# A change to a kernel

A Trainium2 kernel in raw Bass. Each change is traced through the code before it is run; then its result is given, and at the end why.

## The inputs

From the reference program:

~~~python
kernel_name = 'mk_conv_preact_d4_conv_nhwc768_r4_c496a2'
~~~

The reference program's inputs, by name, type and shape:

~~~text
x: float32 [16, 14, 14, 192]
L0_conv_Wx: float32 [576, 192]
L0_conv_bx: float32 [576]
L0_conv_Wh: float32 [576, 192]
L0_conv_bh: float32 [576]
L0_conv_Wp: float32 [192, 192]
L1_conv_qkv_w: float32 [192, 576]
L1_conv_qkv_b: float32 [576]
L1_conv_proj_w: float32 [192, 192]
L1_conv_proj_b: float32 [192]
L1_conv_rel_pos_h: float32 [31, 16]
L1_conv_rel_pos_w: float32 [31, 16]
L2_conv_gate_w: float32 [8, 192]
L2_conv_fc1_w: float32 [8, 512, 192]
L2_conv_fc1_b: float32 [8, 512]
L2_conv_fc2_w: float32 [8, 192, 512]
L2_conv_fc2_b: float32 [8, 192]
L2_conv_w1_w: float32 [512, 192]
L2_conv_w1_b: float32 [512]
L2_conv_w3_w: float32 [512, 192]
L2_conv_w3_b: float32 [512]
L2_conv_w2_w: float32 [192, 512]
L2_conv_w2_b: float32 [192]
L3_conv_qkv_w: float32 [576, 192]
L3_conv_qkv_b: float32 [576]
L3_conv_proj_w: float32 [192, 192]
L3_conv_proj_b: float32 [192]
L3_conv_rel_pos_h: float32 [27, 16]
L3_conv_rel_pos_w: float32 [27, 16]
~~~

## The kernel

This version passes the check below. Parts that the changes do not touch are left out, as marked.

~~~python
import numpy as np
import concourse.bass as bass
from concourse import mybir
from contextlib import ExitStack
f32, f32r = mybir.dt.float32, mybir.dt.float32r
bf16, fp16 = mybir.dt.bfloat16, mybir.dt.float16
ALU = mybir.AluOpType
ACT = mybir.ActivationFunctionType
AXIS = mybir.AxisListType
B, H, W, C = 16, 14, 14, 192
T = H * W
N = B * T
CP, CB = 96, 2
HEADS, HD = 12, 16
PAIRS = HEADS // 2
# ... lines 16 to 18 left out
TB = 2 * T
NT = N // TB
TH = T // 2
# ... lines 22 to 35 left out
    def sb(self, name, shape, dt=f32):
        return self.stack.enter_context(self.nc.sbuf_tensor(f"{self.tag}_{name}", shape, dt))
    def ps(self, name, banks=1):
        return self.stack.enter_context(self.nc.psum_tensor(f"{self.tag}_{name}", [128, banks, 512], f32))
    def sem(self, name):
        self.sems.append(self.nc.alloc_semaphore(f"{self.tag}_{name}"))
        return self.sems[-1]
class GroupNorm:
    CHUNK = 4
    def __init__(self, s, x, xh, xl, place=None, in_psum=None, moments=None, taken=None, avg=None, loads=True):
# ... lines 46 to 93 left out
    def load_x(self, sp, x_dram, chunks=None):
# ... lines 95 to 155 left out
        cols = slice(b * T, (b + 1) * T)
# ... lines 157 to 186 left out
    def scalar(self, act, var_sums, between=None):
# ... lines 188 to 194 left out
        for b in range(B):
            if self.moments is not None and b % self.CHUNK == 0:
                act.wait_ge(self.x_chunk[b // self.CHUNK], 16 * CB)
            for k in range(CB):
                cols = slice(b * T, (b + 1) * T)
                act.activation(self.xh[:CP, k, cols], self.x(k, cols), ACT.Identity, scale=self.rstd[:, k, b:b + 1],
                               bias=self.shift[:, k, b:b + 1]).then_inc(self.xh_ready, 1)
# ... lines 202 to 207 left out
    def tile(self, dve, x, n, added):
        dve.wait_ge(added, 2 * n + 2)
        for b in (2 * n, 2 * n + 1):
            for k, width in enumerate(self.widths):
                dve.bn_stats(self.stats[:width, k, b, :], x(k, slice(b * T, (b + 1) * T))).then_inc(self.chan, 1)
        dve.wait_ge(self.chan, 4 * n + 4)
        for b in (2 * n, 2 * n + 1):
            for k, width in enumerate(self.widths):
                dve.bn_aggr(self.moments[:width, k, b, :], self.stats[:width, k, b, :]).then_inc(self.ready, 1)
# ... lines 217 to 223 left out
        last = pe.matmul(out, w(k), x(k), start=start and n == 0, stop=stop and n == len(terms) - 1)
    return last
def gru_inputs(nc, x_in, group_avg, x_sb, xh, xl, wx_dram, gates_in, cand_in, ahead):
    ROWS_X = CP + 2
    with Scope(nc, "gi") as s:
# ... lines 229 to 232 left out
        ps = s.ps("ps", 4)
# ... lines 234 to 244 left out
        with nc.Block() as block:
# ... lines 246 to 262 left out
            def _(pe):
# ... lines 264 to 266 left out
                for n in range(NT):
                    norm.await_images(pe, 2 * n + 2)
                    cols = slice(n * TB, (n + 1) * TB)
                    for j in range(6):
# ... lines 271 to 277 left out
                        for k in range(CB):
                            rows = CP if k else ROWS_X
# ... lines 280 to 289 left out
                def tile(n):
                    for j in range(4):
                        g = n * 4 + j
                        act.wait_ge(summed, n * 6 + j + 1)
                        act.activation(part(n, j, 0), view(ps[:, (n * 6 + j) % 4, :TB]), ACT.Copy, scale=HSCALE).then_inc(p0, 1)
                        if g >= 1:
                            middle(g - 1)
# ... lines 297 to 304 left out
                def tile(n):
                    for j in range(4):
                        g = n * 4 + j
                        dve.wait_ge(p0, g + 1)
                        if g >= 3:
                            dve.wait_ge(p2, g - 2)
                        dve.scalar_tensor_tensor(view(rest[:, g % 3, :]), view(ps[:, (n * 6 + j) % 4, :TB]), HSCALE, part(n, j, 0),
                                                 ALU.mult, ALU.subtract).then_inc(r1, 1)
                    for j in range(4, 6):
                        dve.wait_ge(summed, n * 6 + j + 1)
                        dve.tensor_copy(cand_in[:, :, j - 4, 2 * n:2 * n + 2], view(ps[:, (n * 6 + j) % 4, :TB])).then_inc(cand_ready, 1)
# ... lines 316 to 318 left out
def gru(nc, gates_in, cand_in, state, w, bhn, ident32, wo_dram, wo, ahead):
    with Scope(nc, "gru") as s:
# ... lines 321 to 330 left out
        reset, keep, rn, cand, tn, kept = (s.sb(n, [128, 2, 2 * B]) for n in names)
# ... lines 332 to 337 left out
        wo_in, wo_padded, wo_high, wo_low = (s.sem(n) for n in ("wo_in", "wo_padded", "wo_high", "wo_low"))
# ... lines 339 to 349 left out
        with nc.Block() as block:
# ... lines 351 to 465 left out
            def _(pool):
# ... lines 467 to 471 left out
                for t in range(T):
# ... lines 473 to 478 left out
                    pool.tensor_tensor(hp[:, 1 - b, KEPT_LOW, :], kept[:, b, :], hp[:, 1 - b, KEPT_HIGH, :], ALU.subtract).then_inc(kept_low, 1)
# ... lines 480 to 492 left out
def gru_out(nc, state, wo, x_sb, x_dram, stored, moments, w_raw, w_parts, xh):
    PARTS = 3
    with Scope(nc, "go") as s:
# ... lines 496 to 498 left out
        ps = s.ps("ps", 4)
        high, low, summed, added = (s.sem(n) for n in ("high", "low", "summed", "added"))
# ... lines 501 to 506 left out
        with nc.Block() as block:
            @block.sync
            def _(sp):
                for n in range(NT):
                    sp.wait_ge(added, 2 * n + 2)
# ... lines 512 to 524 left out
            def _(pe):
                for n in range(NT):
                    pe.wait_ge(low, n + 1)
                    for m in range(CB):
                        i = 2 * n + m
                        if i >= 4:
                            pe.wait_ge(added, i - 3)
# ... lines 532 to 534 left out
            def _(pool):
                for n in range(NT):
# ... lines 537 to 539 left out
                    pool.tensor_tensor(part(sl, n), whole(n), part(sh, n).bitcast(f32), ALU.subtract).then_inc(low, 1)
                pool.wait_ge(w_high, 2)
                pool.tensor_tensor(wl[:, :, :, :], w_raw[0][:, :, :, :], wh[:, :, :, :].bitcast(f32), ALU.subtract).then_inc(w_low, 1)
                pool.tensor_tensor(wvl[:, :, :], w_raw[1][:, :, :], wvh[:, :, :].bitcast(f32), ALU.subtract).then_inc(w_low, 1)
            @block.vector
            def _(dve):
# ... lines 546 to 548 left out
                for n in range(NT):
                    for m in range(CB):
# ... lines 551 to 553 left out
                        dve.scalar_tensor_tensor(x, ps[:CP, i % 4, :TB], 1.0 / HSCALE, x, ALU.mult, ALU.add).then_inc(added, 1)
# ... lines 555 to 557 left out
def gru_layer(nc, ins, x_in, y_out, x_sb, x_stored, moments, ahead):
    with Scope(nc, "l0") as s:
# ... lines 560 to 568 left out
        with Scope(nc, "l0s") as s2:
            state = s2.sb("state", [128, T + 1, 2, B])
            wo = [s2.sb(n, [128, 2, CB, CP], f32r) for n in ("wo_high", "wo_low")]
# ... lines 572 to 580 left out
CHUNKS = ((0, 128), (128, 64))
# ... lines 582 to 595 left out
QUADS = HEADS // 4
ROWS = 106
Q_ROWS, REL_ROWS = 2, 50
AT_REL = 4 * N
AT_W = AT_REL + 2 * 28 * 56
AT_WO = AT_W + 2 * (QUADS * CB * 128 + CB * C)
AT_Q = AT_WO + 2 * QUADS * C
AT_K, AT_V = AT_Q + 2 * N, AT_Q + 4 * N
AT_AVG = AT_V + 1728
AT_AVERAGES = AT_REL
VW = HD + 1
AT_QKA = AT_V + 2 * B * HEADS * VW
AT_QKB = AT_QKA + 2 * N
AT_VS = AT_QKB + 2 * N
ATTENTION = AT_VS + T + TH
class Ahead:
# ... lines 612 to 617 left out
    def weights(self):
        at, parts = AT_W, []
        for dims in ((QUADS, CB, 128), (CB, C)):
            for part in range(2):
                parts.append(self.place(at, *dims, dt=f32r))
                at += int(np.prod(dims))
# ... lines 624 to 633 stand in the diff
    EIGHT = B // 2 * T // 2
    PARTS = 4
    EACH = B // PARTS
    with Scope(nc, tag) as s:
        arena = Arena(nc, s, f"{tag}_arena", ATTENTION)
        padded = ahead.get("xh") if ahead else None
        xh, xl = arena.place(0, CB, N, dt=f32r) if padded is None else padded, arena.place(2 * N, CB, N, dt=f32r)
        p32 = arena.place(0, 4, 2, TB)
        rel_tiles = arena.place(2 * N, N, dt=f32r)
        o_stage = [arena.place(at + half * (N // 2), N // 2) for at in (N, 3 * N, AT_QKB) for half in range(2)]
        o_full = [arena.place(at, N) for at in (2 * N, AT_QKB + N)]
        x_raw, q = arena.place(AT_Q, CB, N) if x_here is None else x_here, arena.place(AT_Q, 2, N, dt=f32r)
        rel_h0, rel_w0 = arena.place(AT_Q, N, dt=f32r), arena.place(AT_Q + N, N, dt=f32r)
        k = arena.place(AT_K, 2, N, dt=f32r)
        v = arena.place(AT_V, 2 * B, HEADS, VW)
        qk_a, qk_b = arena.place(AT_QKA, 2, N, dt=f32r), arena.place(AT_QKB, 2, N, dt=f32r)
        w_raw, at = [], AT_QKB
# ... lines 651 to 653 left out
        xy = arena.place(AT_QKA, CB, N)
        spread = arena.place(AT_W, 2, EIGHT)
        wo = arena.place(AT_WO, 2, CB, CP)
        rh, rl = arena.place(AT_REL, 28, 56, dt=f32r), arena.place(AT_REL + 28 * 56, 28, 56, dt=f32r)
        at = AT_W
# ... lines 659 to 664 left out
        w_split[:len(w_ahead)] = w_ahead
        wh, wl, wvh, wvl = w_split
        const, small = arena.place(AT_VS, T + TH), s.sb("small", [128, CB + 1])
# ... lines 668 to 674 stand in the diff
                         avg=ahead["avg"] if ahead else None, loads=x_here is None)
        mean_sums, var_sums, source_sums = ps[:CP, 0, :CB * B], ps[:CP, 1, :CB * B], ps[:, 2, :2 * B]
        if kept is not None:
            tile_stats = arena.place(AT_V, CB, B, 6)
            new_moments = Moments(s, kept, tile_stats, (CP, CP))
        ident_ready, q_padded, pad_ready, row_ready = s.sem("ident_ready"), s.sem("q_padded"), s.sem("pad_ready"), s.sem("row_ready")
        wo_in, filled, weights_in, rel_in, const_in, x_in_again = s.sem("pick_in"), s.sem("filled"), s.sem("weights_in"), s.sem("rel_in"), s.sem("const_in"), s.sem("x_in_again")
# ... lines 682 to 687 left out
        quarter_in = [s.sem(f"quarter{n}_in") for n in range(PARTS)]
        s_summed, mx_ready, mh_ready, ml_ready = (s.sem(n) for n in "s_summed mx_ready mh_ready ml_ready".split())
        x_ready, x_copied, t_summed, p_ready = (s.sem(n) for n in "x_ready x_copied t_summed p_ready".split())
# ... lines 691 to 697 stand in the diff
        def rel_tile(r):
            quad, j = divmod(r, REL)
            return (rel_h0, rel_w0)[j // 7] if quad == 0 else rel_tiles
# ... lines 701 to 705 left out
        def rel_bank(r):
            return REL0_BANK + r % 2 if r < REL else R_BANK
        def rel_sums(r):
            return ps[:56, rel_bank(r), :448].rearrange("p (u b w) -> p u b w", u=2, b=B)
        rel_of_step = {2 * B * quad + at: REL * (quad + 1) + j for quad in range(QUADS - 1) for j, at in enumerate(REL_STEPS)}
# ... lines 711 to 715 left out
        def last_order(item, value):
            for n in range(2 * NT - 3):
                item(NT + 3 + n)
# ... lines 719 to 724 stand in the diff
                if ahead is None or x_here is not None:
                    sp.dma_start(const[:, :], ins["attention_const"]).then_inc(const_in, 16)
                def load_weights():
# ... lines 728 to 731 left out
                if ahead is not None:
                    if x_here is None:
# ... lines 734 to 736 left out
                    if x_here is None:
                        norm.load_x(sp, x_in, (2, 3))
                elif given is None:
# ... lines 740 to 747 left out
                sp.dma_start(wo[:, :, :, :], ins[tag + "_wo"]).then_inc(wo_in, 16)
                def store_qk(quad, half, terms=range(5)):
                    sp.wait_ge(item_low, NT * quad + 4 * half + 4)
                    cols = slice(half * N // 2, (half + 1) * N // 2)
                    for n in terms:
                        rows, term, part = ((slice(0, 128), 0, 0), (slice(0, 64), 1, 1), (slice(64, 128), 1, 0),
                                            (slice(0, 64), 2, 0), (slice(64, 128), 2, 1))[n]
                        sp.dma_start(qk_dram[quad, rows, term, cols].bitcast(f32), qk_of(quad)[rows, part, cols].bitcast(f32)).then_inc(qk_stored[quad], 16)
# ... lines 756 to 760 left out
                def load(p, part, piece):
                    quad, at = divmod(p, 2)
                    cols = slice(part * EACH * T, (part + 1) * EACH * T)
                    if piece == 0:
                        if p == 0:
                            sp.wait_ge(filled, 2)
                        else:
                            sp.wait_ge(t_summed, B * (p - 1) + EACH * (part + 1))
# ... lines 769 to 775 left out
                    dst, row, src = ((q, Q_ROWS, qk[0]), (k, Q_ROWS, qk[1]), (q, REL_ROWS, rel), (q, 0, k[ROWS:ROWS + 2]))[piece]
                    rows = 2 if piece == 3 else src.shape[0]
                    sp.dma_start(dst[row:row + rows, :, cols].bitcast(f32), src[:, :, cols].bitcast(f32)).then_inc(quarter_in[part], 16)
                def eighth(h):
                    return o_stage[h // 2][:, h % 2 * EIGHT:(h % 2 + 1) * EIGHT]
                def store_sums(h):
                    sp.wait_ge(o_kept, 4 * h + 4)
                    sp.dma_start(sums_dram[h].rearrange("(j n) -> j n", j=4), o_stage[h // 2][HD:128:32, h % 2 * EIGHT:(h % 2 + 1) * EIGHT]).then_inc(sums_stored, 16)
                def load_sums(h):
# ... lines 785 to 788 left out
                def store_reciprocals(h):
                    sp.wait_ge(rec_ready, h + 1)
                    sp.dma_start(rec_dram[h].rearrange("(c n) -> c n", n=32), sums[:, :]).then_inc(rec_stored, 16)
                def load_spread(h):
                    sp.wait_ge(rec_stored, 16 * (h + 1))
                    if h < 2:
                        sp.wait_ge(spread_zero, 1)
                    else:
                        sp.wait_ge(divided, h - 1)
                    for j in range(4):
                        row = rec_dram[h].rearrange("(j n) -> j n", j=4)[j:j + 1, :].to_broadcast([HD, EIGHT])
                        sp.dma_start(spread[32 * j:32 * j + HD, h % 2, :], row).then_inc(spread_in[h % 2], 16)
                def pack(h):
                    p, half = divmod(h, 2)
                    if h == 0:
                        sp.wait_ge(rel_stored, 64 * QUADS)
                    sp.wait_ge(divided, h + 1)
# ... lines 806 to 813 stand in the diff
                    if i < IMAGES and p + 1 < PAIRS and part >= 0:
                        load(p + 1, part, piece)
                    if i < IMAGES and p > 0 and part < 0:
                        load(p, (b + B - EACH - 1) // LOADS, (b + B - EACH - 1) % LOADS)
                    if i % 5 == 3 and i < 50:
                        store_qk(2, i // 25, [i // 5 % 5])
# ... lines 820 to 838 stand in the diff
                store_rel(0, 0)
                store_rel(0, 1)
                if x_stored is not None:
                    sp.wait_ge(x_stored, 16 * NT)
                for part in range(PARTS):
                    for piece in range(LOADS):
                        load(0, part, piece)
                for half in range(2):
# ... lines 847 to 863 stand in the diff
                    sp.wait_ge(extra_in, 16 * len(extra))
            @block.gpsimd
            def _(pool):
                if padded is None:
# ... lines 868 to 872 left out
                for head in range(2):
                    pool.tensor_copy(k[:, head, :].rearrange("p (b t) -> p b t", b=B),
# ... lines 875 to 881 left out
                pool.memset(v[:TH, :, :, HD:], 1.0).then_inc(ones_ready, 1)
                pool.wait_ge(item_summed, QUADS * NT)
                pool.memset(spread[:, :, :], 0.0).then_inc(spread_zero, 1)
                for h in range(2 * PAIRS):
                    o = o_stage[h // 2][:, h % 2 * EIGHT:(h % 2 + 1) * EIGHT]
                    pool.wait_ge(spread_in[h % 2], 64 * (h // 2 + 1))
                    pool.wait_ge(o_kept, 4 * h + 4)
                    pool.wait_ge(sums_stored, 16 * (h + 1))
                    pool.tensor_tensor(o, o, spread[:, h % 2, :], ALU.mult).then_inc(divided, 1)
            @block.tensor
            def _(pe):
                def item(c):
                    quad, n = divmod(c, NT)
                    cols = slice(n * TB, (n + 1) * TB)
# ... lines 896 to 904 left out
                def value(i):
                    if i >= 2:
                        pe.wait_ge(v_ready, i - 1)
                    tok = slice(i * TH, (i + 1) * TH)
# ... lines 909 to 929 left out
                        last = pe.matmul(out, rh[:, n, :], line(low), start=False, stop=True)
                    last.then_inc(rel_summed, 1)
                def logits_by_query(g):
# ... lines 933 to 945 stand in the diff
                    pe.wait_ge(ml_ready, g + 1)
# ... lines 947 to 964 stand in the diff
                    p, c = divmod(n, B // 2)
                    if n == 0:
                        pe.wait_ge(ones_ready, 1)
                        pe.wait_ge(o_cleared, 1)
                    pe.wait_ge(p_ready, 2 * n + 2)
                    if n >= 1:
                        pe.wait_ge(o_kept, n)
                    for keys in range(2):
                        for j in range(4):
                            e, head = divmod(j, 2)
                            out = ps[32 * j:32 * j + VW, O_BANK, :T]
                            values = v[:TH, 2 * (2 * c + e) + keys, 2 * p + head, :]
                            last = pe.matmul(out, values, p32[:TH, (2 * n + e) % 4, head, keys * T:keys * T + T], start=keys == 0, stop=keys == 1)
                    last.then_inc(o_summed, 1)
                if given is None:
# ... lines 980 to 985 left out
                if padded is None:
# ... lines 987 to 997 left out
                pe.wait_ge(v_ready, 2 * B)
                pe.wait_ge(rel_low, REL)
                pe.wait_ge(ident_ready, 1)
# ... lines 1001 to 1025 stand in the diff
                    quad, n = divmod(c, NT)
                    if c == NT:
                        norm.await_images(act, B)
                        act.wait_ge(rl_ready, 1)
# ... lines 1030 to 1036 left out
                def value(i):
                    act.wait_ge(v_summed, i + 1)
                    act.activation(v[:TH, i, :, :HD], ps[:TH, V_BANK + i % 2, :C].rearrange("p (h d) -> p h d", h=HEADS), ACT.Copy).then_inc(v_ready, 1)
                def rel(r):
                    if r == 0:
                        norm.await_images(act, B)
                        if x_stored is not None:
# ... lines 1044 to 1053 left out
                def constants():
                    act.wait_ge(const_in, 16)
                    act.activation(ones_at[:TH, :], ident[:TH, :], ACT.Copy).then_inc(ident_ready, 1)
                if ahead is None:
                    constants()
                norm.scalar(act, var_sums, lambda n: first_items(n - 1) if n >= 1 else None)
                first_items(NT - 1)
                if ahead is not None:
# ... lines 1062 to 1079 stand in the diff
            def _(dve):
                def item(c):
                    quad, n = divmod(c, NT)
                    if c == 0 and w_ahead:
# ... lines 1084 to 1086 left out
                    cols = slice(n * TB, (n + 1) * TB)
                    dve.scalar_tensor_tensor(tile[:, 1, cols], ps[:, c % 4, :TB], signs[:, 0:1], tile[:, 0, cols].bitcast(f32),
                                             ALU.mult, ALU.subtract).then_inc(item_low, 1)
                def rel(r):
                    dve.wait_ge(rel_high, r + 1)
                    dve.tensor_tensor(rel_out(r, 64), rel_sums(r), rel_out(r, 0).bitcast(f32), ALU.subtract).then_inc(rel_low, 1)
                def keep_products(n):
                    p, c = divmod(n, B // 2)
                    dve.wait_ge(o_summed, n + 1)
                    if n == 2 * B:
                        dve.wait_ge(qk_stored[1], 160)
                    dve.tensor_copy(o_stage[p][:, c * T:(c + 1) * T], ps[:, O_BANK, :T]).then_inc(o_kept, 1)
                def reciprocals(h):
                    dve.wait_ge(sums_in, 16 * (h + 1))
                    dve.reciprocal(sums[:, :], sums[:, :]).then_inc(rec_ready, 1)
                if given is None:
# ... lines 1103 to 1113 left out
                first_order(rel, item)
                last_order(item, lambda i: None)
                dve.wait_ge(v_ready, 2 * B)
                dve.memset(ps[:, O_BANK, :], 0.0).then_inc(o_cleared, 1)
# ... lines 1118 to 1150 stand in the diff
def route(nc, ins, x_dram, arena, rows_dram, logits, ident, packed, w13, w2s, wh, wl, w2h, w2l, moments, averages, choices):
    CHUNK, SLOTS = 4, 4
    XA, XB, LA, LB = range(4)
    x = arena.place(0, 2, N)
    xn = arena.place(2 * N, 2, 2, T)
    rows = arena.place(2 * N + 4 * T, SLOTS, 2, 128)
    with Scope(nc, "ro") as s:
# ... lines 1158 to 1163 left out
        ps = s.ps("ps", 4)
# ... lines 1165 to 1177 left out
        def image(b):
            return b // 2, slice(b % 2 * T, b % 2 * T + T)
        def part(b, a):
            n, cols = image(b)
            return packed(n, a)[:, cols]
        with nc.Block() as block:
            @block.sync
            def _(sp):
# ... lines 1186 to 1194 left out
                for i in range(HALVES):
# ... lines 1196 to 1199 left out
                    sp.dma_start(rows_dram[i * TH:(i + 1) * TH].rearrange("t (k c) -> t k c", k=2),
                                 rows[:TH, i % SLOTS, :, :]).then_inc(stored[i % SLOTS], 16)
# ... lines 1202 to 1208 left out
            def _(pool):
                def weight_low(n):
                    if n == 0:
                        pool.wait_ge(high_ready, 1)
                        pool.tensor_tensor(wl[:, :, :], w13[:, :, 0], wh[:, :, 0, :].bitcast(f32), ALU.subtract).then_inc(low_ready, 1)
                    if n == 1:
                        pool.wait_ge(high_ready, 2)
                        pool.tensor_tensor(w2l[:, :, :], w2s[:, :, :], w2h[:, :, :].bitcast(f32), ALU.subtract).then_inc(low_ready, 1)
                    if n == 2:
                        pool.tensor_tensor(wh[64:128, :, 1, :], w13[64:128, :, 1], wh[64:128, :, 1, :].bitcast(f32), ALU.subtract).then_inc(low_ready, 1)
                    pool.wait_ge(low_ready, n + 1)
                for b in range(B):
                    pool.wait_ge(xh_ready, 2 * b + 2)
                    pool.wait_ge(xn_ready, 2 * b + 1)
                    pool.tensor_tensor(part(b, LB)[:64], xn[:64, 1, b % 2, :], part(b, XB)[:64].bitcast(f32),
                                       ALU.subtract).then_inc(lb_ready, 1)
# ... lines 1225 to 1257 left out
            def _(act):
# ... lines 1259 to 1261 left out
                act.activation(std[:, :, :].rearrange("p k b -> p (k b)"), var_sums, ACT.Sqrt, bias=eps[:, :]).then_inc(std_ready, 1)
                act.wait_ge(shift_ready, 1)
                for b in range(B + 2):
# ... lines 1265 to 1269 left out
                    if b < B:
                        if b % CHUNK == 0:
                            act.wait_ge(x_in[b // CHUNK], 48)
                        for k, a in ((1, XB), (0, XA)):
                            act.activation(part(b, a), x[:, k, b * T:(b + 1) * T], ACT.Identity, scale=rstd[:, k, b:b + 1],
                                           bias=shift[:, k, b:b + 1]).then_inc(xh_ready, 1)
# ... lines 1276 to 1284 left out
            def _(dve):
# ... lines 1286 to 1289 left out
                dve.tensor_tensor(dev[:, :, :], moments[:CP, :, :, 0], mean_s[:, :, :], ALU.subtract).then_inc(dev_ready, 1)
# ... lines 1291 to 1293 left out
                dve.tensor_tensor(spread[:, :, :], spread[:, :, :], moments[:CP, :, :, 1], ALU.add).then_inc(spread_ready, 1)
# ... lines 1295 to 1344 left out
def mixture(nc, ins, x_dram, y_dram, arena, rows_dram, picked_dram, logits, ident, packed, wh, wl, w2h, w2l, moments, ahead, choices):
    GATHERS, OUTS, LAG = 6, 4, 5
# ... lines 1347 to 1354 left out
    at = AT_SHARED
# ... lines 1356 to 1369 left out
    with Scope(nc, "mx") as s:
        new_moments = Moments(s, moments, s.sb("tile_stats", [128, 2, B, 6]), (128, 64))
# ... lines 1372 to 1385 left out
        over_steps, before = s.sb("over_steps", [128, E, 25]), s.sb("before", [128, E, E])
# ... lines 1387 to 1390 left out
        at = 0
# ... lines 1392 to 1396 left out
        ps = s.ps("ps", 8)
# ... lines 1398 to 1417 left out
        scaled, mixed, y_turned, added, done = (s.sem(n) for n in "scaled mixed y_turned added done".split())
        def down_of(t):
            return ((m, slice(at, at + width), width) for m, (at, width) in enumerate(CHUNKS))
        with nc.Block() as block:
# ... lines 1422 to 1525 left out
            def _(pe):
# ... lines 1527 to 1550 left out
                for t in range(NT):
                    for f in range(FB):
                        i = 4 * t + f
                        rows = slice(f * 128, (f + 1) * 128)
# ... lines 1555 to 1722 left out
            def _(dve):
# ... lines 1724 to 1819 left out
                def finish(t):
                    dve.wait_ge(xt_in[t % 3], 32 * (t // 3 + 1))
                    for m, cols, width in down_of(t):
                        dve.wait_ge(down_summed, 2 * t + m + 1)
                        x = yx[:width, t % 3, m, :]
                        dve.scalar_tensor_tensor(x, ps_d[:width, m, :TB], b2[:width, m:m + 1], x, ALU.add, ALU.add).then_inc(y_ready, 1)
                for i in range(4 * NT + 1):
                    if i < 4 * NT:
# ... lines 1828 to 1832 left out
                        dve.scalar_tensor_tensor(h32[:, i % 2, :], ps_3[:, i % 2, :TB], b13[:, 1, i % 4:i % 4 + 1], gate[:, i % 2, :],
                                                 ALU.add, ALU.mult).then_inc(h32_ready, 1)
                    if i >= 1:
# ... lines 1836 to 1838 left out
                        dve.tensor_tensor(hl[:, t % 2, f, :], h32[:, j % 2, :], hh[:, t % 2, f, :].bitcast(f32),
                                          ALU.subtract).then_inc(hl_ready, 1)
# ... lines 1841 to 1857 left out
                def low(b):
# ... lines 1859 to 1861 left out
                    dve.tensor_tensor(bl[:, b % 2, :128], ps_x[:, b % 2, :128], bh[:, b % 2, :128].bitcast(f32), ALU.subtract).then_inc(bl_ready, 1)
                    dve.tensor_tensor(bl[:64, b % 2, 128:], ps_x[:64, b % 2, 128:], bh[:64, b % 2, 128:].bitcast(f32), ALU.subtract).then_inc(bl_ready, 1)
                low(0)
                for n in range(BLOCKS + 2):
                    if n + 1 < BLOCKS:
                        low(n + 1)
                    if 1 <= n <= BLOCKS:
# ... lines 1869 to 1872 left out
                        dve.tensor_tensor(hgl[:, b % 2, :], ps_h[:, b % 2, :], hgh[:, b % 2, :].bitcast(f32), ALU.subtract).then_inc(hgl_ready, 1)
                    if n >= 2:
# ... lines 1875 to 1879 left out
                        dve.tensor_tensor(yg[:, b % OUTS, :], ps_y[:, b % 2, C:], yl[:, b % 2, :], ALU.add).then_inc(yg_ready, 1)
                dve.wait_ge(xs_in, 32 * NT)
                for n in range(NT):
                    for j in range(GROUP):
# ... lines 1884 to 1886 left out
                        dve.scalar_tensor_tensor(y, y2[:TH, n % 3, j, :], w2[:TH, i:i + 1], y, ALU.mult, ALU.add).then_inc(mixed, 1)
                    if n >= 1:
                        c = n - 1
                        dve.wait_ge(biased, c + 1)
                        for k, (at, width) in enumerate(CHUNKS):
                            x = xs[:width, k, c * TB:(c + 1) * TB]
                            dve.tensor_tensor(x, x, ps[:width, 2 * (c % 2) + k, :TB], ALU.add).then_inc(added, 1)
                    if n >= 2:
                        new_moments.tile(dve, lambda k, cols: xs[:CHUNKS[k][1], k, cols], n - 2, added)
                c = NT - 1
                dve.wait_ge(biased, c + 1)
                for k, (at, width) in enumerate(CHUNKS):
                    x = xs[:width, k, c * TB:(c + 1) * TB]
                    dve.tensor_tensor(x, x, ps[:width, 2 * (c % 2) + k, :TB], ALU.add).then_inc(added, 1)
                for n in (NT - 2, NT - 1):
                    new_moments.tile(dve, lambda k, cols: xs[:CHUNKS[k][1], k, cols], n, added)
def experts_layer(nc, ins, x_in, y_out, scratch, moments, ahead, averages):
    with Scope(nc, "l2") as s:
# ... lines 1905 to 1908 left out
        packed = packed_tile(arena)
# ... lines 1910 to 1913 left out
def build(nc, ins, out):
# ... lines 1915 to 1919 left out
    with Scope(nc, "to") as s:
# ... lines 1921 to 1926 left out
        attention_layer(nc, "l1", ins, scratch["x1"], halves(scratch["x2"]), scratch["qk"], scratch["rel"], scratch["sums"], scratch["rec"],
                        kept=moments, extra=((averages[0], ins["group_avg"]), (averages[1], ins["avg_out128"])), taken=moments[:CP], ahead=ahead, x_here=x_sb, x_stored=x_stored)
# ... lines 1929 to 1932 left out
def selectors():
# ... lines 1934 to 1938 left out
    sel[REL_ROWS:ROWS] = np.stack([h, w, h, w], 1).reshape(4 * H, T)
# ... lines 1940 to 1942 left out
def lay_out_attention(tag, wqkv, bqkv, wo, bo, rel_h, rel_w):
    o = {}
    wqk = np.zeros((128, QUADS, CB, 128), np.float32)
    rows = wqkv[:, :2 * C].reshape(CB, CP, 2, QUADS, 4, HD)
    wqk[:CP] = rows.transpose(1, 3, 0, 2, 4, 5).reshape(CP, QUADS, CB, 128)
    wqk[CP, :, 0] = bqkv[:2 * C].reshape(2, QUADS, 4, HD).transpose(1, 0, 2, 3).reshape(QUADS, 128)
    o["_wqk"] = wqk
    wv = np.zeros((128, CB, C), np.float32)
    wv[:CP] = wqkv[:, 2 * C:].reshape(CB, CP, C).transpose(1, 0, 2)
    wv[CP, 0] = bqkv[2 * C:]
    o["_wv"] = wv
    r = np.zeros((2, 4, HD, H + W, 4, H), np.float32)
    for n in range(H):
        for a, table in ((0, rel_h), (H, rel_w)):
            for head in range(4):
# ... lines 1958 to 1964 stand in the diff
    o["_small"][:, CB] = np.repeat(np.array([1.0, HD ** -0.5], np.float32), 64)
    return {tag + k: v for k, v in o.items()}
def channels(a):
    a = np.asarray(a)
    return np.ascontiguousarray(np.moveaxis(a.reshape(*a.shape[:-1], CB, CP), (-1, -2), (0, 1)))
def twice(a):
    return np.stack([a[..., :128], np.concatenate([a[..., 128:], a[..., 128:]], -1)], -2)
def lay_out_experts(a):
# ... lines 1973 to 1987 left out
    w2 = a["L2_conv_fc2_w"].reshape(E, C, FB, 128).transpose(0, 3, 2, 1).reshape(E, 128, FB * C)
# ... lines 1989 to 1991 left out
    row = np.arange(128)[:, None]
    shared = [np.arange(128), np.arange(BLOCKS), None, (np.arange(E)[None] < np.arange(E)[:, None]).ravel(),
              np.arange(25) * LANES, np.arange(2 * HALVES) + 1, None, None]
    shared[2] = 2 * N + TH + row + LANES * np.arange(BLOCKS)[None]
    shared[6] = row
# ... lines 1997 to 2028 left out
def kernel(**inputs):
# ... lines 2030 to 2033 left out
    ins = {k[3:-5]: nc.dram_tensor(k, v.shape, mybir.dt.from_np(v.dtype), kind="ExternalInput").ap() for k, v in arrays.items()}
# ... lines 2035 to 2038 left out
~~~

## The check

Each version is built for the chip and then run in the instruction-level simulator with its race detector on. The run must end, and the outputs must be finite and agree with the reference within bounds. A version can fail by a data race, a semaphore race, a deadlock, NaN or inf, wrong values, a read of memory that it has not written, or a refusal by the build. The simulator fills memory that was never written with NaN and refuses most reads of bytes that still belong to an earlier tile.

## Change 1, to the kernel above

~~~diff
--- before.py
+++ after.py
@@ -624,10 +624,10 @@
         return parts
 def attention_layer(nc, tag, ins, x_in, y_out, qk_dram, rel_dram, sums_dram, rec_dram, given=None, kept=None, extra=(), taken=None, ahead=None, x_here=None, x_stored=None):
     IMAGES = PAIRS * B
-    LAG = 3
+    LAG = 5
     REL = 14
     REL_STEPS = (1, 2, 3, 4, 5, 6, 7, 11, 12, 13, 14, 15, 16, 17)
-    S_BANK, R_BANK, T_BANK, O_BANK = 0, 2, 3, 7
+    S_BANKS, R_BANK, T_BANK, O_BANK = (0, 3), 2, 5, 7
     REL0_BANK, V_BANK = 4, 6
     EARLY_V = 16
     LOADS = 4
@@ -668,7 +668,7 @@
         sel, ident = const[:, :T], const[:, T:]
         bias, signs = small[:CP, :CB], small[:, CB:]
         sums = s.sb("sums", [TH, 32])
-        mt, ones_at = s.sb("mt", [128, 4, 2], bf16), s.sb("ones_at", [128, TH], bf16)
+        mt, ones_at = s.sb("mt", [128, 2, 4, 2], bf16), s.sb("ones_at", [128, TH], bf16)
         ps = s.ps("ps", 8)
         norm = GroupNorm(s, lambda block, cols: x_raw[:CP, block, cols], xh, xl,
                          place=v[:, EARLY_V:, :, :].rearrange("p i h c -> p (i h c)"), in_psum=ps[:, REL0_BANK:REL0_BANK + 2, :], moments=given, taken=taken,
@@ -691,7 +691,8 @@
         o_cleared, o_summed, o_kept = s.sem("o_cleared"), s.sem("o_summed"), s.sem("o_kept")
         extra_in = s.sem("extra_in")
         sums_stored, sums_in, rec_ready, rec_stored = (s.sem(n) for n in "sums_stored sums_in rec_ready rec_stored".split())
-        spread_zero, spread_in, divided, packed = s.sem("spread_zero"), [s.sem("spread0_in"), s.sem("spread1_in")], s.sem("divided"), [s.sem("packed0"), s.sem("packed1")]
+        spread_zero, spread_in, divided = s.sem("spread_zero"), [s.sem("spread0_in"), s.sem("spread1_in")], s.sem("divided")
+        packed = [[s.sem(f"packed_rows{block}_half{half}") for half in range(2)] for block in range(2)]
         y_summed, added, stored = (s.sem(n) for n in "y_summed added stored".split())
         def qk_of(quad):
             return (qk_a, qk_b, qk_a)[quad]
@@ -719,6 +720,10 @@
                 if n < 8:
                     for i in range(EARLY_V + 2 * n, EARLY_V + 2 * n + 2):
                         value(i)
+        def y_bank(n, m):
+            return 2 * (n % 4) + m
+        def projected_at(n, m):
+            return 4 * (n // 2) + 2 * m + n % 2
         with nc.Block() as block:
             @block.sync
             def _(sp):
@@ -806,8 +811,13 @@
                     for j in range(4):
                         e, head = divmod(j, 2)
                         row = 32 * (p % 4) + HD * head
-                        place = o_full[p // 4][row:row + HD, half * N // 2:(half + 1) * N // 2].rearrange("r (c e t) -> r c e t", c=4, e=2)[:, :, e, :]
-                        sp.dma_start(place, eighth(h)[32 * j:32 * j + HD, :].rearrange("r (c t) -> r c t", c=4)).then_inc(packed[half], 16)
+                        to = o_full[p // 4][:, half * N // 2:(half + 1) * N // 2].rearrange("r (c o e t) -> r c o e t", c=2, o=2, e=2)[:, :, :, e, :]
+                        of = eighth(h)[32 * j:32 * j + HD, :].rearrange("r (c o t) -> r c o t", c=2, o=2)
+                        if p < 4:
+                            sp.dma_start(to[row:row + HD], of).then_inc(packed[0][half], 16)
+                        else:
+                            for odd in range(2):
+                                sp.dma_start(to[64 * odd + row:64 * odd + row + HD, :, odd, :], of[:, :, odd, :]).then_inc(packed[1][half], 16)
                 def main_step(i):
                     p, b = divmod(i, B)
                     part, piece = divmod(b - EACH - 1, LOADS)
@@ -820,19 +830,19 @@
                     if i - 1 in rel_of_step and rel_of_step[i - 1] % 7 == 6:
                         quad, j = divmod(rel_of_step[i - 1], REL)
                         store_rel(quad, j // 7)
-                    n = (i - 2 * B - REL_STEPS[-1] - 2) // 4
-                    if i == 2 * B + REL_STEPS[-1] + 2 + 4 * n and 0 <= n < NT:
+                    n = (i - 5 * B) // 2
+                    if i == 5 * B + 2 * n and 0 <= n < NT:
                         if n == 0:
                             sp.wait_ge(rel_summed, QUADS * REL)
                             sp.wait_ge(qk_stored[2], 160)
                         cols = slice(n * TB, (n + 1) * TB)
                         sp.dma_start(xy[:CP, :, cols], x_in[:, :, cols]).then_inc(x_in_again, 16)
-                    for at, act_on in ((11, store_sums), (13, load_sums), (17, store_reciprocals), (19, load_spread)):
+                    for at, act_on in ((13, store_sums), (15, load_sums), (18, store_reciprocals), (20, load_spread)):
                         if i >= at and (i - at) % 8 == 0 and (i - at) // 8 < 2 * PAIRS - 1:
                             act_on((i - at) // 8)
                     if i >= 54:
                         for h in range(2 * PAIRS - 1):
-                            if i == max(8 * h + 23, 54 + 2 * h):
+                            if i == max(8 * h + 24, 54 + 2 * h) and h < 2 * PAIRS - 2:
                                 pack(h)
                 for half in range(2):
                     store_qk(0, half)
@@ -847,17 +857,17 @@
                     store_qk(1, half)
                 for i in range(IMAGES + LAG + 1):
                     main_step(i)
-                pack(2 * PAIRS - 2)
                 last = 2 * PAIRS - 1
                 store_sums(last)
                 load_sums(last)
+                pack(last - 1)
                 store_reciprocals(last)
                 load_spread(last)
                 pack(last)
                 for place, source in extra:
                     sp.dma_start(place, source).then_inc(extra_in, 16)
                 for m in range(NT):
-                    sp.wait_ge(added, 2 * m + 2)
+                    sp.wait_ge(added, 4 * (m // 2) + 4)
                     sp.dma_start(y_out[:, :, m * TB:(m + 1) * TB], xy[:CP, :, m * TB:(m + 1) * TB]).then_inc(stored, 16)
                 sp.wait_ge(stored, 16 * NT)
                 if extra:
@@ -933,13 +943,13 @@
                     p, b = divmod(g, B)
                     if b % EACH == 0:
                         pe.wait_ge(quarter_in[b // EACH], 16 * LOADS * (p + 1))
-                    if g >= 1:
-                        pe.wait_ge(ml_ready, g)
+                    if g >= 2:
+                        pe.wait_ge(ml_ready, g - 1)
                     keys = slice(b * T, (b + 1) * T)
                     for head in range(2):
                         for half in range(2):
                             queries = slice(b * T + half * TH, b * T + (half + 1) * TH)
-                            last = pe.matmul(ps[:TH, S_BANK + head, half * T:half * T + T], q[:, head, queries], k[:, head, keys],
+                            last = pe.matmul(ps[:TH, S_BANKS[g % 2] + head, half * T:half * T + T], q[:, head, queries], k[:, head, keys],
                                              start=True, stop=True)
                     last.then_inc(s_summed, 1)
                 def maxima_to_rows(g):
@@ -947,18 +957,18 @@
                     if g >= 1:
                         pe.wait_ge(x_copied, g)
                     for n in range(4):
-                        last = pe.matmul(ps[64:66, R_BANK, n * TH:n * TH + TH], mt[:TH, n, :], ones_at[:TH, :], start=True, stop=True)
+                        last = pe.matmul(ps[64:66, R_BANK, n * TH:n * TH + TH], mt[:TH, g % 2, n, :], ones_at[:TH, :], start=True, stop=True)
                     last.then_inc(x_ready, 1)
                 def logits_by_key(g):
                     b = g % B
                     pe.wait_ge(x_copied, g + 1)
-                    if g >= 2:
-                        pe.wait_ge(p_ready, g - 1)
+                    if g >= 1:
+                        pe.wait_ge(p_ready, g)
                     queries = slice(b * T, (b + 1) * T)
                     for head in range(2):
                         for half in range(2):
                             keys = slice(b * T + half * TH, b * T + (half + 1) * TH)
-                            last = pe.matmul(ps[:TH, T_BANK + 2 * (g % 2) + head, half * T:half * T + T], k[:, head, keys],
+                            last = pe.matmul(ps[:TH, T_BANK + head, half * T:half * T + T], k[:, head, keys],
                                              q[:, head, queries], start=True, stop=True)
                     last.then_inc(t_summed, 1)
                 def weigh_values(n):
@@ -1001,25 +1011,35 @@
                 for i in range(IMAGES + LAG):
                     if i < IMAGES:
                         logits_by_query(i)
-                    if 1 <= i <= IMAGES:
-                        maxima_to_rows(i - 1)
+                    if 3 <= i <= IMAGES + 2:
+                        logits_by_key(i - 3)
                     if i in rel_of_step:
                         rel(rel_of_step[i])
                     if i >= LAG and (i - LAG) % 2 == 1:
                         weigh_values((i - LAG) // 2)
                     if 1 <= i <= IMAGES:
-                        logits_by_key(i - 1)
-                pe.wait_ge(wo_in, 16)
-                for n in range(NT):
-                    if n % (NT // 2) == 0:
-                        pe.wait_ge(packed[n // (NT // 2)], 64 * PAIRS)
-                    if n >= 2:
-                        pe.wait_ge(added, 2 * n - 2)
+                        maxima_to_rows(i - 1)
+                def project_first(n):
                     cols = slice(n * TB, (n + 1) * TB)
                     for m in range(CB):
-                        out = ps[:CP, 2 * (n % 2) + m, :TB]
-                        pe.matmul(out, wo[:, 0, m, :], o_full[0][:, cols], start=True, stop=False)
-                        pe.matmul(out, wo[:64, 1, m, :], o_full[1][:64, cols], start=False, stop=True).then_inc(y_summed, 1)
+                        if n >= NT // 2:
+                            pe.wait_ge(added, projected_at(n - NT // 2, m) + 1)
+                        elif 2 * n + m == O_BANK:
+                            pe.wait_ge(o_kept, PAIRS * B // 2)
+                        pe.matmul(ps[:CP, y_bank(n, m), :TB], wo[:, 0, m, :], o_full[0][:, cols], start=True, stop=False)
+                def project_last(n):
+                    for m in range(CB):
+                        for odd in range(2):
+                            rows, cols = slice(64 * odd, 64 * odd + 64), slice((n + odd) * TB, (n + odd + 1) * TB)
+                            pe.matmul(ps[:CP, y_bank(n + odd, m), :TB], wo[rows, 1, m, :], o_full[1][rows, cols], start=False, stop=True).then_inc(y_summed, 1)
+                pe.wait_ge(wo_in, 16)
+                for half in range(2):
+                    pe.wait_ge(packed[0][half], 64 * 4)
+                    for n in range(4 * half, 4 * half + 4):
+                        project_first(n)
+                    pe.wait_ge(packed[1][half], 128 * 2)
+                    for n in range(4 * half, 4 * half + 4, 2):
+                        project_last(n)
             @block.scalar
             def _(act):
                 def item(c):
@@ -1062,18 +1082,17 @@
                     constants()
                 first_order(rel, item)
                 last_order(item, value)
-                for i in range(IMAGES + 2):
+                for i in range(IMAGES + 3):
+                    if i >= 3:
+                        g = i - 3
+                        act.wait_ge(t_summed, g + 1)
+                        if g >= 4 and g % 2 == 0:
+                            act.wait_ge(o_summed, g // 2 - 1)
+                        act.activation(p32[:TH, g % 4, :, :], ps[:TH, T_BANK:T_BANK + 2, :TB], ACT.Exp).then_inc(p_ready, 1)
                     if 1 <= i <= IMAGES:
                         b = (i - 1) % B
                         act.wait_ge(x_ready, i)
                         act.activation(q[0:2, :, b * T:(b + 1) * T], ps[64:66, R_BANK, :TB].rearrange("p (h t) -> p h t", h=2), ACT.Copy).then_inc(x_copied, 1)
-                    if i >= 2:
-                        g = i - 2
-                        act.wait_ge(t_summed, g + 1)
-                        if g >= 4 and g % 2 == 0:
-                            act.wait_ge(o_summed, g // 2 - 1)
-                        banks = ps[:TH, T_BANK + 2 * (g % 2):T_BANK + 2 * (g % 2) + 2, :TB]
-                        act.activation(p32[:TH, g % 4, :, :], banks, ACT.Exp).then_inc(p_ready, 1)
                     if i in rel_of_step:
                         rel(rel_of_step[i])
             @block.vector
@@ -1118,33 +1137,34 @@
                 for i in range(IMAGES + LAG):
                     if i < IMAGES:
                         dve.wait_ge(s_summed, i + 1)
-                        m = ps[:TH, S_BANK, 400:404]
-                        dve.tensor_reduce(m, ps[:TH, S_BANK:S_BANK + 2, :TB].rearrange("p c (h k) -> p c h k", h=2),
+                        at = S_BANKS[i % 2]
+                        m = ps[:TH, at, 400:404]
+                        dve.tensor_reduce(m, ps[:TH, at:at + 2, :TB].rearrange("p c (h k) -> p c h k", h=2),
                                           AXIS.X, ALU.max).then_inc(mx_ready, 1)
                         dve.wait_ge(mx_ready, i + 1)
-                        if i >= 1:
-                            dve.wait_ge(x_ready, i)
-                        dve.tensor_copy(mt[:TH, :, 0], m).then_inc(mh_ready, 1)
+                        if i >= 2:
+                            dve.wait_ge(x_ready, i - 1)
+                        dve.tensor_copy(mt[:TH, i % 2, :, 0], m).then_inc(mh_ready, 1)
                         dve.wait_ge(mh_ready, i + 1)
-                        dve.tensor_tensor(mt[:TH, :, 1], m, mt[:TH, :, 0], ALU.subtract).then_inc(ml_ready, 1)
+                        dve.tensor_tensor(mt[:TH, i % 2, :, 1], m, mt[:TH, i % 2, :, 0], ALU.subtract).then_inc(ml_ready, 1)
                     if i >= LAG and (i - LAG) % 2 == 1:
                         keep_products((i - LAG) // 2)
                     if i in rel_of_step:
                         rel(rel_of_step[i])
-                    if i >= 15 and i % 8 == 7 and (i - 15) // 8 < 2 * PAIRS - 1:
-                        reciprocals((i - 15) // 8)
-                for h in range((IMAGES + LAG - 1 - 15) // 8 + 1, 2 * PAIRS):
-                    reciprocals(h)
+                    if i >= 17 and i % 8 == 1:
+                        reciprocals((i - 17) // 8)
+                reciprocals(2 * PAIRS - 1)
                 dve.wait_ge(x_in_again, 16 * NT)
-                for n in range(NT):
+                for two_tiles in range(0, NT, 2):
                     for m in range(CB):
-                        x = xy[:CP, m, n * TB:(n + 1) * TB]
-                        dve.wait_ge(y_summed, 2 * n + m + 1)
-                        dve.scalar_tensor_tensor(x, ps[:CP, 2 * (n % 2) + m, :TB], bias[:, m:m + 1], x, ALU.add, ALU.add).then_inc(added, 1)
-                    if kept is not None and n >= 1:
-                        new_moments.tile(dve, lambda k, cols: xy[:CP, k, cols], n - 1, added)
-                if kept is not None:
-                    new_moments.tile(dve, lambda k, cols: xy[:CP, k, cols], NT - 1, added)
+                        for n in (two_tiles, two_tiles + 1):
+                            x = xy[:CP, m, n * TB:(n + 1) * TB]
+                            dve.wait_ge(y_summed, projected_at(n, m) + 1)
+                            dve.scalar_tensor_tensor(x, ps[:CP, y_bank(n, m), :TB], bias[:, m:m + 1], x, ALU.add, ALU.add).then_inc(added, 1)
+                    if kept is not None and two_tiles != NT // 2 - 2:
+                        dve.wait_ge(added, 2 * two_tiles + 4)
+                        for n in {0: (0, 1), 4: (2, 3, 4, 5), 6: (6, 7)}[two_tiles]:
+                            new_moments.tile(dve, lambda k, cols: xy[:CP, k, cols], n, added)
 def packed_tile(arena):
     t = arena.place(AT_PACKED, NT, 4, TB, dt=f32r)
     return lambda n, a: t[:, n, a, :]
@@ -1958,7 +1978,7 @@
                 r[0, head, :, a + n, head, :] = table[n:n + H][::-1].T
     o["_rel"] = r.reshape(128, H + W, 4 * H)
     w = np.zeros((128, 2, CB, CP), np.float32)
-    w[:, 0], w[:64, 1] = wo[:128].reshape(128, CB, CP), wo[128:].reshape(64, CB, CP)
+    w[:, 0], w[:64, 1], w[64:, 1] = wo[:128].reshape(128, CB, CP), wo[128:].reshape(64, CB, CP), wo[128:].reshape(64, CB, CP)
     o["_wo"] = w
     o["_small"] = np.zeros((128, CB + 1), np.float32)
     o["_small"][:CP, :CB] = bo.reshape(CB, CP).T
~~~

### Trace

1. Hunks in order.
- Constants: LAG 3→5; S_BANKS (0,3), so S pairs are 0,1 and 3,4; R stays 2; T is 5,6; O stays 7.
- `mt` becomes [128,2,4,2].
- `packed` becomes four semaphores; `y_bank` and `projected_at` are new.
- `pack`: new access patterns; for p≥4 the odd tiles go to rows 64..127.
- SP schedule: xy reload, sums, reciprocals, spread and packs move.
- SP tail: order of packs, and store waits on `added`.
- PE: query logits take two bank pairs, key logits one; loop order changes.
- PE projection: split in first and last parts.
- ACT: exp lags by 3 and precedes the copy.
- DVE: two mt slots, moved reciprocals, new final order.
- Host: `_wo` rows 64.. hold a copy of term 1.

2. PSUM at the start of the main loop. Banks 4 and 5 held rel sums (`REL0_BANK + r % 2`), closed by `pe.wait_ge(rel_low, REL)`. Banks 6 and 7 held values, closed by `pe.wait_ge(v_ready, 2 * B)`; the O clear is closed by `o_cleared`. Items use `ps[:, c % 4, :TB]`: items 20 to 23 sit in banks 0 to 3. Query logits g=0 write banks 0,1 as in the version that passes. Query logits g=1 now write banks 3,4 with only `if g >= 2` guarding. Can item 23 in bank 3 be unread? In the old code bank 3 was first written after `x_copied`, hence after DVE's items. The printed waits on v_ready stop at item 18, since values end at n=7. A further printed guard is `quarter_in[0]` ≥ 64 at g=0, fed by `load(0, ...)`, some of whose lines are left out, as is the body of PE's `item`. The old g=0 write needed items 20 and 21 read on the same terms, so an unprinted ordering carries this start. Whether it also reaches 22 and 23 cannot be read; this stays open as the main risk.

3. S and mt rotation. g=2 reuses banks 0,1 after `ml_ready` ≥ 1: reduction, copy and subtract of g=0 are done. g=95 waits 94, so item 93 has finished with banks 3,4. mt slot i%2 waits `x_ready` ≥ i-1, so `maxima_to_rows(i-2)` has read it. At i=2 that is x_ready 1, given at PE step 1, and PE step 2's queries need only ml_ready 1. No cycle.

4. T and R. `logits_by_key(g)` waits `p_ready` ≥ g, so exp g-1 has left banks 5,6. ACT at step i does exp(i-3), needing key logits issued at PE step i, which need x_copied i-2 (ACT step i-2) and p_ready i-3 (ACT step i-1). Both lie behind. R rows 64:66 wait `x_copied`; rel sums use partitions 0..55 of bank 2. The Trainium skill's PSUM page says bits and collisions go by bank and 32-partition quadrant; 0..63 and 64..95 differ, so these do not disturb each other.

5. p32 and weigh. exp(4) writes slot 0 after `o_summed` ≥ 1, weigh n=0 at PE step 6; ACT step 7. Middle: g=48 waits 23, weigh 22 reads images 44,45. Last: PE i=100 gives n=47 and waits p_ready 96; ACT range 99 ends with g=95. DVE keeps n=47 at i=100 too. All 48 occur.

6. SP steps. `load(p + 1, part, piece)` at i=16p+5+4·part+piece waits t_summed 16p+4·part+4, reached at PE step 16p+4·part+6; the images are needed at 16(p+1)+4·part. No block. Sums: o_kept 4h+4 comes at step 8h+12, store at 8h+13, load 8h+15, DVE reciprocal at 8h+17 (h=10 at 97, then 11), store 8h+18, spread 8h+20. For h=10: 93, 95, 98, 100, inside range 102. Packs run h=0..9 in the loop (h=9 at 96), then 10 and 11. Pack 9 needs divided 10, whose spread went out at 92. The tail runs `load_sums(last)` before `pack(last - 1)`; spread 10 is already issued, so it completes.

7. xy reload moves to i=80..94, behind rel_summed 42 and qk_stored[2]. Last rel step is 49, and the qk stores end before 50. Satisfied early.

8. Pack shapes. Half columns are 1568 = 2·2·2·196; `of` is 784 = 2·2·196. Image 4c+2o+e, tile parity o, agrees with the old order. For p<4: 4 heads-pairs × 4 × 16 = 256 = `64 * 4`. For p≥4: 2 × 4 × 2 × 16 = 256 = `128 * 2`. Rows for p=4,5 are 0..63 plus 64·odd, filled only for matching tiles.

9. Does `project_last` read unwritten rows? Odd tile columns use rows 64..127, written by the odd DMA; even use 0..63. `wo[rows, 1]` rows 64.. come from the host copy through the whole-tile DMA. Nothing unwritten is read.

10. Banks at projection. Bank 2n+m for n=0..3. Banks 0,1,3,4: `maxima_to_rows(95)` waited ml_ready 96. Bank 2: key logits 95 waited x_copied 96. Banks 5,6: weigh 47 waited p_ready 96. Bank 7: `o_kept` ≥ 48. Each bank has one open group, so the `start=True` of another bank clears nothing here. Row tiles 0 and 64 are issued next to each other into different banks (y_bank(n) and y_bank(n+1)), which suits the skill's rule on row tiles.

11. Counts. y_summed order n,m,odd equals `projected_at`: tile 1, m=0 gives 1; tile 7, m=1 gives 15. DVE adds in the same order. Tile 4, m=0 waits added 1, tile 5, m=0 waits 2, tile 4, m=1 waits 3: each is its old bank's read. DVE's first eight adds need only half 0, so no cycle. Moments: tiles 0,1 at added 4, tiles 2..5 at 12, tiles 6,7 at 16, in ascending order for `chan`. Stores wait 4, 4, 8, 8 ... 16: both m of the tile are done.

12. Space and build: mt grows by 16 bytes per partition and there are two more semaphores; the subtract has one PSUM input. Nothing printed makes these illegal.

13. Weighing: rotations, counts and schedules close. The riskiest new access is the g=1 write to bank 3. Its close is the start ordering, whose waits are partly unprinted; a data race there is the main alternative. The expectation is a pass.

Verdict before the run: it passes the check (chance of passing: 73 in 100).

### Result

The version passed the check. It also gave the right result on a Trainium2 chip.

## Why change 1 passed

A near version failed with a data race:

~~~text
RaceCondition: Single-core race (core 0)
READ(l1_arena_22_21139) without proper synchronization with prior op WRITE(l1_arena_22_21139) which is DVE instruction #2944, but this READ is only synchronized with DVE instructions through #2943.
[cut]
~~~

From that version to this one:

~~~diff
--- before.py
+++ after.py
@@ -1163,4 +1163,5 @@
                             dve.scalar_tensor_tensor(x, ps[:CP, y_bank(n, m), :TB], bias[:, m:m + 1], x, ALU.add, ALU.add).then_inc(added, 1)
                     if kept is not None and two_tiles != NT // 2 - 2:
+                        dve.wait_ge(added, 2 * two_tiles + 4)
                         for n in {0: (0, 1), 4: (2, 3, 4, 5), 6: (6, 7)}[two_tiles]:
                             new_moments.tile(dve, lambda k, cols: xy[:CP, k, cols], n, added)
~~~

The place that could most easily have broken is the `bn_stats` read of `xy` after the reordered final adds. The adds now run per pair of tiles, m outermost: tile 0 m=0, tile 1 m=0, tile 0 m=1, tile 1 m=1, as `projected_at` numbers them. `new_moments.tile` still opens with `dve.wait_ge(added, 2 * n + 2)`. For n=0 that is 2, which covers only the two m=0 adds. Its k=1 read needs the third. By that wait alone all even tiles fall one short: tile 2 waits 6 and needs 7 (though its group runs after the adds of tiles 4 and 5, whose `y_summed` waits already follow PE's wait for `added` 8), tile 4 waits 10 and needs 11, tile 6 waits 14 and needs 15. Odd tiles wait for exactly what they need.

`dve.wait_ge(added, 2 * two_tiles + 4)` raises the waits to 4, 12 and 16 before the groups (0, 1), (2, 3, 4, 5) and (6, 7). The near version lacks only this line. Its message names a read of `l1_arena` after DVE write #2944 but synchronized only through #2943: likely the third and second adds, read by tile 0's k=1 `bn_stats`.

In the earlier kernel the adds ran tile by tile, so 2n+2 was exact. The skill's VectorE page has the ground: DRAIN does not make a same-engine read after write safe. The message agrees. The near version on a chip: not run.

The trace in hindsight. Step 11 decided the case: it gave "tiles 0,1 at added 4, tiles 2..5 at 12, tiles 6,7 at 16", which recounts correctly. It did not set these against the wait inside `tile`, 2n+2, which even tiles outrun by one, so the new wait's purpose went unsaid. Step 13 named bank 3 at g=1 as the riskiest access instead. Steps 2 and 13 rested on left-out lines there; the run shows no race reported on bank 3, without showing which line orders it.

To carry over. When a change reorders Vector writes that increment one counting semaphore, recompute each later same-engine reader's threshold from the new order, helpers with a wait built in included. Program order does not cover the read.
